# A change to a kernel

A Trainium2 kernel in raw Bass. Each change is traced through the code before it is run; then its result is given, and at the end why.

## The inputs

From the reference program:

~~~python
kernel_name = 'mk_perceiver_d2_seqx_r4_2c201e'
~~~

The reference program's inputs, by name, type and shape:

~~~text
x: float32 [1, 128, 256]
ctx_768: float32 [1, 12544, 192]
L0_xattn_Wq: float32 [256, 512]
L0_xattn_Wk: float32 [192, 512]
L0_xattn_Wv: float32 [192, 512]
L0_xattn_Wo: float32 [512, 256]
L0_xattn_bo: float32 [256]
L0_attn_Wq: float32 [256, 256]
L0_attn_Wk: float32 [256, 256]
L0_attn_Wv: float32 [256, 256]
L0_attn_Wo: float32 [256, 256]
L0_ffn_router_w: float32 [256, 16]
L0_ffn_router_b: float32 [16]
L0_ffn_w_gate: float32 [16, 256, 352]
L0_ffn_w_up: float32 [16, 256, 352]
L0_ffn_w_down: float32 [16, 352, 256]
L0_ffn_sw_gate: float32 [256, 352]
L0_ffn_sw_up: float32 [256, 352]
L0_ffn_sw_down: float32 [352, 256]
L1_xattn_Wq: float32 [256, 256]
L1_xattn_bq: float32 [256]
L1_xattn_Wk: float32 [192, 256]
L1_xattn_bk: float32 [256]
L1_xattn_Wv: float32 [192, 256]
L1_xattn_bv: float32 [256]
L1_xattn_Wo: float32 [256, 256]
L1_xattn_bo: float32 [256]
L1_attn_Wq: float32 [256, 256]
L1_attn_bq: float32 [256]
L1_attn_Wk: float32 [256, 256]
L1_attn_bk: float32 [256]
L1_attn_Wv: float32 [256, 256]
L1_attn_bv: float32 [256]
L1_attn_Wo: float32 [256, 256]
L1_attn_bo: float32 [256]
L1_attn_g1: float32 [256]
L1_attn_be1: float32 [256]
L1_attn_W1: float32 [256, 1024]
L1_attn_b1: float32 [1024]
L1_attn_W2: float32 [1024, 256]
L1_attn_b2: float32 [256]
L1_attn_g2: float32 [256]
L1_attn_be2: float32 [256]
L1_ffn_Wr: float32 [256, 8]
L1_ffn_W1: float32 [8, 256, 1024]
L1_ffn_b1: float32 [8, 1024]
L1_ffn_W2: float32 [8, 1024, 256]
L1_ffn_b2: float32 [8, 256]
~~~

## The kernel

This version passes the check below. Parts that the changes do not touch are left out, as marked.

~~~python
from contextlib import ExitStack
import numpy as np
import concourse.bass as bass
from concourse import mybir
F32 = mybir.dt.float32
F32R = mybir.dt.float32r
U32 = mybir.dt.uint32
BF16 = mybir.dt.bfloat16
ALU = mybir.AluOpType
ACT = mybir.ActivationFunctionType
AX = mybir.AxisListType.X
P = 128
D = 256
DK = 2
C = 192
CB = C - P
S = 12544
TILES = S // P
GT = 2
GROUPS = TILES // GT
GK = GT * P
RAW = 2 * GK
UNITS = 4
HEADS = (8, 16)
HD = (64, 16)
SLOTS = 2
F0 = 352
F0T = 3
E0 = 16
CAP = 20
# ... lines 31 to 33 left out
TOPK = 32
W1 = DK * F1T * P + F1T * D + F1T
QS = P + P + CB + 1
LOWEST = -3.0e38
def xq_offsets(layer):
    inner = HEADS[layer] * HD[layer]
    nb = inner // P
    at, o = {}, 0
    for name, n in ((("wq", DK * inner), ("wk", nb * QS)) if layer == 0 else
                    (("wq", DK * 512), ("wka", D), ("wkb", D), ("bk", D), ("bv", D), ("bq", UNITS))) + (
                    ("wva", inner), ("wvb", inner), ("wo", nb * D), ("bo", D)):
        at[name] = o
        o += n
    return at, o
XQ0, XQ0W = xq_offsets(0)
XQ1, XQ1W = xq_offsets(1)
CONST = {"ident": 0, "before": 128, "causal": 256, "mask2": 384, "mask8": 386, "iota": 394, "rb": 410, "rw": 426,
         "mask4": 458, "pick": 462}
CONSTW = 464
LA = {"wq": 0, "wk": 512, "wv": 1024, "wo": 1536}
LB = {"wq": 0, "wk": 512, "wv": 1024, "wo": 1536, "wr": 2048, "bqk": 2064, "bv": 2576, "bo": 2832,
      "g1": 3088, "be1": 3344, "b2": 3600, "g2": 3856, "be2": 4112, "b1": 4368}
LBW = 4376
FFW = DK * 1024 + F1T * D
def perceiver(nc, x_in, ctx_in, xq0_in, xq1_in, const_in, la_in, lb_in, ff_in, ex0_in, ex1_in, b2_in, k_mem, v_mem, out):
    with ExitStack() as stack:
        def sb(name, shape, dt=F32):
            return stack.enter_context(nc.sbuf_tensor(name, shape, dt))
        names = {}
        def sem(name):
            if name not in names:
                names[name] = stack.enter_context(nc.semaphore(name))
            return names[name]
        ps = stack.enter_context(nc.psum_tensor("ps", [P, 8, 512], F32))
# ... lines 68 to 71 left out
        t_e = [sb(f"t_e{s}", [CB + 2, GK], F32R) for s in range(SLOTS)]
        q_ha = sb("q_ha", [P, 2048], F32R)
# ... lines 74 to 76 left out
        q_le = sb("q_le", [CB + 1, 2048], F32R)
        kk = (q_la, q_b)
        ke = (q_he, sb("ke", [P, 1024], F32R))
# ... lines 80 to 84 left out
        ring = sb("ring", [P, 4 * W0])
        wa = sb("wa", [P, XQ0W])
        wx1 = sb("wx1", [P, XQ1W])
        cst = sb("cst", [P, CONSTW])
# ... lines 89 to 99 left out
        ones = sb("ones", [P, CB])
        x = sb("x", [P, D])
        xn = sb("xn", [P, D])
# ... lines 103 to 117 left out
        q_all = probs[:, 2048:4096]
# ... lines 119 to 122 left out
        def tile_buffer(layer, slot, j):
            return 2 * slot + j if layer == 0 else j
        def front_bank(layer, q):
            return q if layer == 0 else 4 * q
        def back_bank(layer, q):
            return 4 + q if layer == 0 else 2
        def unit_halves(tile, odd, rows=slice(0, CB)):
            return tile[rows, :].rearrange("p (b w k) -> p w b k", w=2, k=GK)[:, odd]
        def chain(eng, name):
            count = [0]
            def link(ins):
                count[0] += 1
                ins.then_inc(sem(name), 1)
                eng.wait_ge(sem(name), count[0])
            return link
        def ctx_count(phase, slot, g):
            per_phase = (GROUPS + 1) // 2 if slot == 0 else GROUPS // 2
            return 16 * (phase * per_phase + 1) + 8 * (g - slot)
        def kv_count(slot, g):
            return 16 + 8 * (g - slot)
        def groups(eng, body):
            body(0, 0, True)
            body(1, 1, True)
            with eng.Fori(1, GROUPS // 2) as i:
                body(2 * i, 0, False)
                body(2 * i + 1, 1, False)
            body(GROUPS - 1, 0, False)
        @block.sync
        def _(sp):
            sp.dma_start(x[:], x_in).then_inc(sem("x_loaded"), 16)
            sp.dma_start(cst[:], const_in).then_inc(sem("const_loaded"), 16)
            wk0 = XQ0["wk"]
            sp.dma_start(wa[:, 0:wk0], xq0_in[:, 0:wk0]).then_inc(sem("wq0_loaded"), 16)
            sp.dma_start(wa[:, wk0:XQ0W], xq0_in[:, wk0:XQ0W]).then_inc(sem("xq0_loaded"), 16)
            def load(layer, g, slot, first):
                if not first:
                    sp.wait_ge(sem(f"hi{layer}"), g - 1)
                sp.dma_start(raw[slot][:], ctx_in[g]).then_inc(sem(f"ctx{slot}"), 16)
            def load_all(g, slot, first):
                if not first:
                    sp.wait_ge(sem("split0"), g - 1)
                sp.dma_start(raw[slot][:], ctx_in[g]).then_inc(sem(f"ctx{slot}"), 16)
            def store_kv(g, slot):
                sp.wait_ge(sem("staged"), 2 * g + 2)
                at = slot * 1024
                sp.dma_start(v_mem[g], stage[:, at:at + 512]).then_inc(sem(f"kv_out{slot}"), 16)
                sp.dma_start(k_mem[g], stage[:, at + 512:at + 1024]).then_inc(sem(f"kv_out{slot}"), 16)
            def load_kv(g, slot, first):
                at = slot * 1024
                if not first:
                    sp.wait_ge(sem("kk"), g - 1)
                sp.dma_start(kv_sb[:, at + 512:at + 1024], k_mem[g]).then_inc(sem(f"k_in{slot}"), 16)
                if not first:
                    sp.wait_ge(sem("v_sb1"), (g - 1) * GT)
                sp.dma_start(kv_sb[:, at:at + 512], v_mem[g]).then_inc(sem(f"v_in{slot}"), 16)
            def max_row(layer):
                sp.wait_ge(sem("max_t"), layer + 1)
                sp.dma_start(scr[CB:CB + 1, 0:HEADS[layer] * P], m_t[0:HEADS[layer], :]).then_inc(sem("max_row"), 16)
# ... lines 181 to 215 left out
        def _(pool):
# ... lines 217 to 220 left out
            def load0(e, slot):
                pool.dma_start(ring[:, slot * W0:(slot + 1) * W0], ex0_in[e]).then_inc(sem(f"ring{slot}"), 16)
            for e in range(4):
                load0(e, e)
            one = ones[:, 0:1].to_broadcast([P, GK])
            def round_hi(g, slot, first):
                pool.wait_ge(sem(f"ctx{slot}"), ctx_count(0, slot, g))
                if not first:
                    pool.wait_ge(sem("s1b_0"), (g - 1) * GT * UNITS1[0])
                pool.tensor_tensor(t_e[slot][0:CB, :], raw[slot][0:CB, GK:2 * GK], one[0:CB], ALU.mult)
                pool.tensor_tensor(t_ha[slot][:], raw[slot][:, 0:GK], one, ALU.mult).then_inc(sem("hi0"), 1)
            def split_all(g, slot, first):
# ... lines 233 to 235 left out
                r = raw[slot]
                pool.tensor_tensor(t_e[slot][0:CB, :], r[0:CB, GK:2 * GK], one[0:CB], ALU.mult)
                pool.tensor_tensor(t_ha[slot][:], r[:, 0:GK], one, ALU.mult)
                pool.tensor_tensor(t_b[slot][:], r[:, GK:2 * GK], one, ALU.mult).then_inc(sem("part1"), 1)
                pool.wait_ge(sem("part1"), 2 * g + 1)
                pool.tensor_tensor(t_la[slot][:], r[:, 0:GK], t_ha[slot][:].bitcast(F32), ALU.subtract)\
                    .then_inc(sem("part1"), 1)
                pool.wait_ge(sem("part1"), 2 * g + 2)
                pool.tensor_tensor(t_b[slot][CB:P, :], r[CB:P, GK:2 * GK], t_b[slot][CB:P, :].bitcast(F32),
                                   ALU.subtract).then_inc(sem("hi1"), 1)
                pool.wait_ge(sem("hi1"), g + 1)
            pool.wait_ge(sem("ones"), 1)
            groups(pool, round_hi)
            pool.wait_ge(sem("x_done"), 1)
            pool.dma_start(wa[:, 0:FFW], ff_in).then_inc(sem("ff_loaded"), 16)
            pool.wait_ge(sem("x_done"), 2)
            pool.dma_start(wlb[:], lb_in).then_inc(sem("lb_loaded"), 16)
            with pool.Fori(0, 3) as i:
                for k in range(4):
                    pool.wait_ge(sem("down0"), 4 * i + k + 1)
                    load0(4 * i + k + 4, k)
            pool.wait_ge(sem("down0"), 13)
            load0(16, 0)
            pool.wait_ge(sem("down0"), E0 + 1)
            pool.dma_start(ring[:, 0:W1], ex1_in[0]).then_inc(sem("big0"), 16)
            pool.dma_start(ring[:, W1:2 * W1], ex1_in[1]).then_inc(sem("big1"), 16)
            pool.wait_ge(sem("split0"), GROUPS)
            pool.wait_ge(sem("pv0"), 2 * TILES)
            groups(pool, split_all)
            pool.wait_ge(sem("x_done"), 4)
            pool.dma_start(probs[:], ex1_in[2]).then_inc(sem("big2"), 16)
            pool.dma_start(wide[:], ex1_in[3]).then_inc(sem("big3"), 16)
            big = (ring[:, 0:W1], ring[:, W1:2 * W1], probs[:], wide[:])
            for e in range(4, E1):
                pool.wait_ge(sem("down1"), e - 3)
                pool.dma_start(big[e % 4], ex1_in[e]).then_inc(sem(f"big{e % 4}"), 16)
        @block.scalar
        def _(act):
            def root(n):
                act.wait_ge(sem("var"), n + 1)
                act.activation(stat[:, n, 9:10], stat[:, n, 8:9], ACT.Sqrt).then_inc(sem("std"), 1)
            def keep_half(layer, t, q, first):
                units, depth = UNITS1[layer], DEPTH1[layer]
                if not first:
                    act.wait_ge(sem(f"run{layer}"), t - depth + 1)
                for u in range(units):
                    act.wait_ge(sem(f"s1b_{layer}"), t * units + u + 1)
                    c = (q * units + u) * 512
                    act.copy(half16[:, c:c + 512], ps[:, back_bank(layer, q) + u, :]).then_inc(sem(f"half{layer}"), 1)
            def exps(layer, t, j, first):
                units = HEADS[layer] // 4
                if layer == 0:
                    act.wait_ge(sem("v_psum0"), t + 1)
                    if not first:
                        act.wait_ge(sem("pv0"), (t - 1) * units)
                    act.copy(v_sb[j][:], ps[:, v_bank[j], :]).then_inc(sem("v_sb0"), 1)
                    if not first:
                        act.wait_ge(sem("lsum"), t - 1)
# ... lines 294 to 300 left out
            def keep_keys(g, slot, first):
                act.wait_ge(sem("k1"), g + 1)
                if not first:
                    act.wait_ge(sem("s1b_1"), (g - 1) * GT * UNITS1[1])
                act.copy(ke[slot][:, 0:512], ps[:, 6, :]).then_inc(sem("keys1"), 1)
                if not first:
                    act.wait_ge(sem(f"kv_out{slot}"), 2 * kv_count(slot, g - 2))
                act.copy(stage[:, slot * 1024 + 512:(slot + 1) * 1024], ps[:, 6, :]).then_inc(sem("staged"), 1)
            def keep_values(g, slot):
                act.wait_ge(sem("v1"), g + 1)
                act.copy(stage[:, slot * 1024:slot * 1024 + 512], ps[:, 7, :]).then_inc(sem("staged"), 1)
            def pass1(layer):
                def body(g, slot, first, last=False):
                    if layer == 1 and not last:
                        keep_keys(g + 1, 1 - slot, first and slot == 0)
                    for j in range(GT):
                        q = tile_buffer(layer, slot, j)
                        keep_half(layer, g * GT + j, q, first and (slot == 0 or layer == 0))
                        if layer == 1 and j == 0 and not last:
                            keep_values(g + 1, 1 - slot)
                if layer == 1:
                    keep_keys(0, 0, True)
                    keep_values(0, 0)
                body(0, 0, True)
                body(1, 1, True)
                with act.Fori(1, GROUPS // 2) as i:
                    body(2 * i, 0, False)
                    body(2 * i + 1, 1, False)
                body(GROUPS - 1, 0, False, True)
            def pass2(layer):
                def body(g, slot, first):
                    for j in range(GT):
                        exps(layer, g * GT + j, j, first and slot == 0)
                groups(act, body)
            def cross(layer):
                root(3 * layer)
                pass1(layer)
                pass2(layer)
            cross(0)
            root(1)
            for c in range(4):
                act.wait_ge(sem("logit_a"), c + 1)
                act.activation(run[:, c * 512:(c + 1) * 512], run[:, c * 512:(c + 1) * 512], ACT.Exp)\
                   .then_inc(sem("prob_a"), 1)
            for c in range(4):
                act.wait_ge(sem("pt_psum"), c + 1)
                act.copy(scr[:, c * 512:(c + 1) * 512], ps[:, 2 + c, :]).then_inc(sem("pt"), 1)
            root(2)
            act.wait_ge(sem("logit_r"), 1)
            act.activation(sm[:, 16:32], sm[:, 0:16], ACT.Exp).then_inc(sem("prob_r"), 1)
            def silu(e, par):
                act.wait_ge(sem("up0"), e + 1)
                if not (isinstance(e, int) and e < 2):
                    act.wait_ge(sem("hid0"), e - 1)
                act.activation(probs[:, par * 1024:par * 1024 + 384], ps[:, par, 0:384], ACT.Silu)\
                   .then_inc(sem("silu"), 1)
# ... lines 357 to 377 left out
            act.activation(sm[:, 16:24], sm[:, 0:8], ACT.Exp).then_inc(sem("prob_r"), 1)
            big = (ring[:, 0:W1], ring[:, W1:2 * W1], probs[:], wide[:])
            for e in range(E1):
                act.wait_ge(sem("up1"), e + 1)
# ... lines 382 to 389 left out
        def _(pe):
            def turn_x(n, k, src):
                pe.wait_ge(sem("xn"), n + 1)
                pe.transpose(ps[:, 7, 0:128], src[:, 0:128], ident)
                pe.transpose(ps[:, 7, 128:256], src[:, 128:256], ident).then_inc(sem("xt_psum"), 1)
                pe.wait_ge(sem("xt"), k + 1)
            def mm(o, l, r, k, n, **more):
                return pe.matmul(o, l, r, start=(k == 0), stop=(k == n - 1), **more)
            def fold():
                pe.wait_ge(sem("wq0_loaded"), 16)
                inner = HEADS[0] * HD[0]
                for b in range(4):
                    for k in range(DK):
                        c = XQ0["wq"] + k * inner + b * P
                        last = mm(ps[:, 0, b * P:(b + 1) * P], wa[:, c:c + P], xt[:, k * P:(k + 1) * P], k, DK)
                last.then_inc(sem("q_psum"), 1)
                pe.wait_ge(sem("q_diag"), 1)
                pe.wait_ge(sem("xq0_loaded"), 16)
                for c in range(2):
                    for part, (o, m) in enumerate(((0, P), (P, P), (2 * P, CB + 1))):
                        for b in range(2 * c, 2 * c + 2):
                            last = mm(ps[0:m, 1 + 3 * c + part, (b % 2) * 256:(b % 2) * 256 + 256],
                                      wa[:, XQ0["wk"] + b * QS + o:XQ0["wk"] + b * QS + o + m],
                                      scr[:, b * 256:(b + 1) * 256], 0, 1)
                    last.then_inc(sem("q_folded"), 1)
                pe.wait_ge(sem("q_chunk"), 2)
            def queries1():
                pe.wait_ge(sem("xq1_loaded"), 16)
                for u in range(UNITS):
                    for k in range(DK):
                        c = XQ1["wq"] + k * 512 + u * P
                        last = mm(ps[:, 0, u * P:(u + 1) * P], wx1[:, c:c + P], xt[:, k * P:(k + 1) * P], k, DK)
                last.then_inc(sem("q_psum"), 1)
# ... lines 423 to 436 left out
            def values1(g, slot, first):
                if not first:
                    pe.wait_ge(sem("staged"), 2 * g)
                for j in range(GT):
                    ks = slice(j * P, (j + 1) * P)
                    o = ps[:, 7, j * D:(j + 1) * D]
                    mm(o, t_ha[slot][:, ks], wv_ha[:, 0:D], 0, 5)
                    mm(o, t_ha[slot][:, ks], wv_la[:, 0:D], 1, 5)
                    mm(o, t_la[slot][:, ks], wv_ha[:, 0:D], 2, 5)
                    mm(o, t_b[slot][:, ks], wv_hb[:, 0:D], 3, 5)
                    last = mm(o, t_b[slot][0:CB, ks], wv_lb[:, 0:D], 4, 5)
                last.then_inc(sem("v1"), 1)
            def cross(layer):
# ... lines 450 to 503 left out
                def turn_lanes(heads, bank):
                    for n, h in enumerate(heads):
                        last = pe.transpose(ps[:, bank + n // 4, (n % 4) * P:(n % 4 + 1) * P],
                                            run[:, h * P:(h + 1) * P], ident)
                    return last
                pe.wait_ge(sem(f"front{layer}"), TILES)
                turn_lanes(range(heads // 2), (2, 6)[layer]).then_inc(sem("lanes_f"), 1)
                pe.wait_ge(sem("lanes"), layer + 1)
                turn_lanes(range(heads // 2, heads), (3, 0)[layer]).then_inc(sem("lanes_t"), 1)
                pe.wait_ge(sem("max_q"), layer + 1)
                pe.transpose(ps[0:heads, 4, 0:P], sm[:, 0:heads], ident).then_inc(sem("max_psum"), 1)
                def values(t, j, slot, skip):
                    if not skip:
                        pe.wait_ge(sem("v_sb0"), t - 1)
                    ks = slice(j * P, (j + 1) * P)
                    o = ps[:, v_bank[j], :]
                    mm(o, t_ha[slot][:, ks], wv_ha[:], 0, 5)
                    mm(o, t_ha[slot][:, ks], wv_la[:], 1, 5)
                    mm(o, t_la[slot][:, ks], wv_ha[:], 2, 5)
                    mm(o, t_b[slot][:, ks], wv_hb[:], 3, 5)
                    mm(o, t_b[slot][0:CB, ks], wv_lb[:], 4, 5).then_inc(sem("v_psum0"), 1)
                def scores2(t, j, slot, u, skip):
# ... lines 526 to 528 left out
                    ks = slice(j * P, (j + 1) * P)
                    cs = slice(u * 512, (u + 1) * 512)
                    o = ps[:, s_bank[layer][u], :]
                    if layer == 0:
                        mm(o, t_ha[slot][:, ks], q_ha[:, cs], 0, 5)
                        mm(o, t_ha[slot][:, ks], q_la[:, cs], 1, 5)
                        mm(o, t_la[slot][:, ks], q_ha[:, cs], 2, 5)
                        mm(o, t_b[slot][:, ks], q_b[:, cs], 3, 5)
                        if skip and u == 0:
                            pe.wait_ge(sem("shift"), 1)
                        last = mm(o, t_e[slot][0:CB + 1, ks], q_le[:, cs], 4, 5)
                    else:
                        us = slice(u * GK + j * P, u * GK + (j + 1) * P)
                        mm(o, kk[slot][:, us], q_ha[:, cs], 0, 2)
                        if skip and u == 0:
                            pe.wait_ge(sem("shift"), 2)
                        last = mm(o, ke[slot][0:CB + 1, us], q_le[:, cs], 1, 2)
                    last.then_inc(sem(f"s2_{layer}"), 1)
                def products(t, j, slot, u, start, stop):
                    pe.wait_ge(sem(f"exp{layer}"), t * units2 + u + 1)
                    if u == 0:
                        pe.wait_ge(sem(f"v_sb{layer}"), t + 1)
                    for k in range(4):
                        h = 4 * u + k
                        e = probs[:, j * 2048 + h * P:j * 2048 + (h + 1) * P]
                        if layer == 0:
                            last = pe.matmul(ps[64 * (k % 2):64 * (k % 2) + 64, 4, (h // 2) * P:(h // 2 + 1) * P],
                                             v_sb[j][:, h * 64:(h + 1) * 64], e,
                                             start=(start and h < 2), stop=stop, skip_group_check=True)
                        else:
                            last = pe.matmul(ps[32 * k:32 * k + 32, 4, u * P:(u + 1) * P], v_sb[j][:, h * 32:(h + 1) * 32],
                                             e, start=(start and u == 0), stop=stop, skip_group_check=True)
                    last.then_inc(sem(f"pv{layer}"), 1)
                def step(g, slot, j, first=False, last=False):
                    t = g * GT + j
                    ns, nj = (slot, 1) if j == 0 else (1 - slot, 0)
                    if j == 1 and not last:
                        pe.wait_ge(sem("split0" if layer == 0 else "kk"), g + 2)
                    if layer == 0 and not last:
                        values(t + 1, nj, ns, first and slot == 0 and j == 0)
                    for u in range(units2):
                        if not last:
                            scores2(t + 1, nj, ns, u, False)
                    for u in range(units2):
                        products(t, j, slot, u, first and slot == 0 and j == 0, last)
                def pair(g, slot, first):
                    step(g, slot, 0, first)
                    step(g, slot, 1, first)
                pe.wait_ge(sem("split0" if layer == 0 else "kk"), 1)
                if layer == 0:
                    values(0, 0, 0, True)
                for u in range(units2):
                    scores2(0, 0, 0, u, True)
                pair(0, 0, True)
                pair(1, 1, True)
                with pe.Fori(1, GROUPS // 2) as i:
                    pair(2 * i, 0, False)
                    pair(2 * i + 1, 1, False)
                step(GROUPS - 1, 0, 0)
                step(GROUPS - 1, 0, 1, last=True)
            cross(0)
            pe.wait_ge(sem("lsum"), TILES)
            for h in range(8):
                last = pe.matmul(ps[64 * (h % 2):64 * (h % 2) + 64, 5, (h // 2) * P:(h // 2 + 1) * P], ones[:],
                                 run[:, h * P:(h + 1) * P], start=(h < 2), stop=True, skip_group_check=True)
            last.then_inc(sem("den_psum"), 1)
            pe.wait_ge(sem("ot"), 1)
            for b in range(4):
                last = mm(ps[:, 6, 0:D], qt[:, b * P:(b + 1) * P], wa[:, XQ0["wo"] + b * D:XQ0["wo"] + (b + 1) * D], b, 4)
            last.then_inc(sem("y"), 1)
            turn_x(1, 1, xn)
            pe.wait_ge(sem("la_loaded"), 16)
            for i, name in enumerate(("wq", "wk")):
                for b in range(2):
                    for k in range(DK):
                        c = LA[name] + k * D + b * P
# ... lines 605 to 622 left out
            def project(n, src, w, at):
                pe.wait_ge(sem("head_out"), n + 1)
                pe.transpose(ps[:, 7, 0:128], src[:, 0:128], ident)
                pe.transpose(ps[:, 7, 128:256], src[:, 128:256], ident).then_inc(sem("head_t_psum"), 1)
                pe.wait_ge(sem("head_t"), n + 1)
                for k in range(DK):
                    last = mm(ps[:, 5, 0:D], xt[:, k * P:(k + 1) * P], w[:, at + k * D:at + (k + 1) * D], k, DK)
                last.then_inc(sem("y"), 1)
            project(0, yb, wlb, LA["wo"])
            turn_x(2, 2, xn)
            for k in range(DK):
                last = mm(ps[:, 6, 0:E0], xt[:, k * P:(k + 1) * P], cst[:, CONST["rw"] + k * E0:CONST["rw"] + (k + 1) * E0], k, DK)
            last.then_inc(sem("router"), 1)
            def up0(e, slot, par):
                first = isinstance(e, int)
                pe.wait_ge(sem(f"ring{slot}"), 16 * (e // 4 + 1) if first else 4 * (e - slot) + 16)
                if not (first and e < 2):
                    pe.wait_ge(sem("hid0"), e - 1)
                w = ring[:, slot * W0:(slot + 1) * W0]
                for i in range(2):
                    for m in range(F0T):
                        for k in range(DK):
                            c = (i * DK + k) * F0T * P + m * P
                            last = mm(ps[:, 2 * i + par, m * P:(m + 1) * P], w[:, c:c + P], xt[:, k * P:(k + 1) * P], k, DK)
                last.then_inc(sem("up0"), 1)
            def down0(e, slot, par):
                pe.wait_ge(sem("hid0"), e + 1)
                if not (isinstance(e, int) and e < 2):
                    pe.wait_ge(sem("acc0"), e - 1)
                w = ring[:, slot * W0 + 4 * F0T * P:(slot + 1) * W0]
                for m in range(F0T):
                    last = mm(ps[:, 4 + par, 0:D], probs[:, 2048 + par * 1024 + m * P:2048 + par * 1024 + (m + 1) * P],
                              w[:, m * D:(m + 1) * D], m, F0T)
                last.then_inc(sem("down0"), 1)
            up0(0, 0, 0)
            pe.wait_ge(sem("chosen"), 1)
# ... lines 659 to 712 left out
            def up1(e):
                pe.wait_ge(sem(f"big{e % 4}"), 16 * (e // 4 + 1))
                if e >= 2:
                    pe.wait_ge(sem("gelu1"), e - 1)
                for m in range(F1T):
                    for k in range(DK):
                        c = k * F1T * P + m * P
                        last = mm(ps[:, 2 * (e % 2) + m // 4, (m % 4) * P:(m % 4 + 1) * P], big[e % 4][:, c:c + P],
                                  xt[:, k * P:(k + 1) * P], k, DK)
                last.then_inc(sem("up1"), 1)
            def down1(e):
                pe.wait_ge(sem("gelu1"), e + 1)
                if e >= 2:
                    pe.wait_ge(sem("acc1"), e - 1)
                for m in range(F1T):
                    c = DK * F1T * P + m * D
                    last = mm(ps[:, 4 + e % 2, 0:D], wa[:, (e % 2) * 1024 + m * P:(e % 2) * 1024 + (m + 1) * P],
                              big[e % 4][:, c:c + D], m, F1T)
                last.then_inc(sem("down1"), 1)
# ... lines 732 to 744 left out
        def _(dve):
            link = chain(dve, "dve_step")
            dve.wait_ge(sem("x_loaded"), 16)
            def norm(n, src, dst, eps, scale=None, shift=None):
                link(dve.bn_stats(stat[:, n, 0:6], src[:]))
                link(dve.bn_aggr(stat[:, n, 6:8], stat[:, n, 0:6]))
                dve.tensor_scalar(stat[:, n, 8:9], stat[:, n, 7:8], eps, None, ALU.add).then_inc(sem("var"), 1)
                dve.wait_ge(sem("std"), n + 1)
                link(dve.reciprocal(stat[:, n, 10:11], stat[:, n, 9:10]))
                last = dve.tensor_scalar(dst[:], src[:], stat[:, n, 6:7], stat[:, n, 10:11], ALU.subtract, ALU.mult)
                if scale is not None:
                    link(last)
                    link(dve.tensor_tensor(dst[:], dst[:], scale, ALU.mult))
                    last = dve.tensor_tensor(dst[:], dst[:], shift, ALU.add)
                last.then_inc(sem("xn"), 1)
                dve.wait_ge(sem("xn"), n + 1)
            def take_xt(k):
                dve.wait_ge(sem("xt_psum"), k + 1)
                dve.tensor_copy(xt[:], ps[:, 7, 0:D]).then_inc(sem("xt"), 1)
            def spread(ap, n):
                return ap.unsqueeze(2).to_broadcast([P, ap.shape[1], n])
            def fold():
                dve.wait_ge(sem("q_psum"), 1)
                link(dve.tensor_scalar(qt[:], ps[:, 0, :], float(HD[0]) ** -0.5, None, ALU.mult))
                for b in range(4):
                    last = dve.tensor_tensor(
                        scr[:, b * 2 * P:(b + 1) * 2 * P].rearrange("p (h q) -> p h q", h=2),
                        qt[:, b * P:(b + 1) * P].unsqueeze(1).to_broadcast([P, 2, P]),
                        spread(cst[:, CONST["mask2"]:CONST["mask2"] + 2], P), ALU.mult)
                last.then_inc(sem("q_diag"), 1)
                for c in range(2):
                    dve.wait_ge(sem("q_folded"), c + 1)
                    b = 1 + 3 * c
                    cs = slice(c * 512, (c + 1) * 512)
                    dve.tensor_copy(q_ha[:, cs], ps[:, b, :])
                    dve.tensor_copy(q_b[:, cs], ps[:, b + 1, :])
                    link(dve.tensor_copy(q_he[0:CB + 1, cs], ps[0:CB + 1, b + 2, :]))
                    dve.tensor_tensor(q_la[:, cs], ps[:, b, :], q_ha[:, cs].bitcast(F32), ALU.subtract)
                    dve.tensor_tensor(q_le[0:CB, cs], ps[0:CB, b + 2, :], q_he[0:CB, cs].bitcast(F32), ALU.subtract)\
                       .then_inc(sem("q_chunk"), 1)
            def queries1():
# ... lines 786 to 789 left out
                for u in range(UNITS):
                    last = dve.tensor_tensor(
                        q_all[:, u * 512:(u + 1) * 512].rearrange("p (h q) -> p h q", h=4),
                        qt[:, u * P:(u + 1) * P].unsqueeze(1).to_broadcast([P, 4, P]),
                        spread(cst[:, CONST["mask4"]:CONST["mask4"] + 4], P), ALU.mult)
                link(last)
                for b, q in enumerate((q_la, q_b)):
                    dve.tensor_copy(q[0:CB, 0:512], q_all[0:CB, b * 1024:b * 1024 + 512])
                    last = dve.tensor_copy(q[CB:P, 512:1024], q_all[CB:P, b * 1024 + 512:(b + 1) * 1024])
                last.then_inc(sem("q_diag"), 1)
            def clear1():
                for q in (q_la, q_b):
                    dve.memset(q[CB:P, 0:512].bitcast(F32), 0.0)
                    dve.memset(q[0:CB, 512:1024].bitcast(F32), 0.0)
                for i in range(2):
                    link(dve.memset(v_sb[i][:], 0.0))
                    link(dve.memset(v_sb[i][:].rearrange("p (h w) -> p h w", w=32)[:, :, 16:17], 1.0))
                clear_maxima(1)
            def clear_maxima(layer):
                half = HEADS[layer] * 64
                dve.memset(run[:, 0:half], LOWEST)
                link(dve.memset(half16[:, 2048:2048 + half], LOWEST))
            def value_his(n, va, vb):
                link(dve.tensor_copy(wv_ha[:, 0:n], va))
                link(dve.tensor_copy(wv_hb[:, 0:n], vb))
            def value_los(n, va, vb):
                link(dve.tensor_tensor(wv_la[:, 0:n], va, wv_ha[:, 0:n].bitcast(F32), ALU.subtract))
                link(dve.tensor_tensor(wv_lb[:, 0:n], vb[0:CB, :], wv_hb[0:CB, 0:n].bitcast(F32), ALU.subtract))
            def key_parts():
# ... lines 819 to 823 left out
                link(dve.tensor_copy(wk_he[0:CB, :], kb[0:CB, :]))
                link(dve.tensor_tensor(wk_la[:], ka, wk_ha[:].bitcast(F32), ALU.subtract))
                link(dve.tensor_tensor(wk_le[0:CB, :], kb[0:CB, :], wk_he[0:CB, :].bitcast(F32), ALU.subtract))
                link(dve.tensor_copy(wk_he[two, :], bk))
                link(dve.tensor_tensor(yb[two, 0:D], bk, wk_he[two, :].bitcast(F32), ALU.subtract))
                link(dve.tensor_scalar(yb[two, 0:D], yb[two, 0:D], cst[two, CONST["pick"] + 1:CONST["pick"] + 2], None, ALU.mult))
                link(dve.scalar_tensor_tensor(wk_le[two, :], wk_he[two, :].bitcast(F32),
                                              cst[two, CONST["pick"]:CONST["pick"] + 1], yb[two, 0:D], ALU.mult, ALU.add))
                link(dve.tensor_copy(wk_he[two, :], wk_le[two, :].bitcast(F32)))
            def cross(layer):
# ... lines 834 to 838 left out
                if layer == 0:
                    fold()
                else:
                    queries1()
                run16 = half16[:, 2048:2048 + half]
# ... lines 844 to 851 left out
                        b = front_bank(layer, q)
                        dve.tensor_tensor(r, ps[:, b:b + half // 512, :].rearrange("p b n -> p (b n)"), r, ALU.max)\
                           .then_inc(sem(f"front{layer}"), 1)
                        dve.wait_ge(sem(f"half{layer}"), (t + 1) * UNITS1[layer])
                        if not (first and slot == 0 and j == 0):
                            dve.wait_ge(sem(f"run{layer}"), t)
                        dve.tensor_tensor(run16, half16[:, q * half:(q + 1) * half], run16, ALU.max)\
                           .then_inc(sem(f"run{layer}"), 1)
                groups(dve, maxima)
                dve.wait_ge(sem(f"run{layer}"), TILES)
                dve.tensor_copy(run[:, half:2 * half], run16).then_inc(sem("lanes"), 1)
                if layer == 0:
                    va, vb = wa[:, XQ0["wva"]:XQ0["wva"] + 512], wa[:, XQ0["wvb"]:XQ0["wvb"] + 512]
                    value_his(512, va, vb)
                else:
                    for s in range(SLOTS):
                        dve.memset(ke[s][CB:CB + 1, :].bitcast(F32), 1.0)
                    link(dve.tensor_copy(q_ha[:], q_all))
                for name, bank, at in (("lanes_f", (2, 6)[layer], 0), ("lanes_t", (3, 0)[layer], heads // 2)):
                    dve.wait_ge(sem(name), layer + 1)
                    last = dve.tensor_reduce(sm[:, at:at + heads // 2],
                                             ps[:, bank:bank + heads // 8, :].rearrange("p b (h n) -> p (b h) n", n=P),
                                             AX, ALU.max)
                    if at == 0:
                        link(last)
                last.then_inc(sem("max_q"), 1)
                dve.wait_ge(sem("max_psum"), layer + 1)
                dve.tensor_copy(m_t[0:heads, :], ps[0:heads, 4, 0:P]).then_inc(sem("max_t"), 1)
                if layer == 0:
                    value_los(512, va, vb)
                else:
                    link(dve.tensor_tensor(q_le[0:CB, :], q_all[0:CB, :], q_ha[0:CB, :].bitcast(F32), ALU.subtract))
                def split(g, slot, first):
                    dve.wait_ge(sem(f"ctx{slot}"), ctx_count(1, slot, g))
                    if not first:
                        dve.wait_ge(sem("v_psum0"), (g - 1) * GT)
                        dve.wait_ge(sem("s2_0"), (g - 1) * GT * units2)
                    r = raw[slot]
                    dve.tensor_copy(t_ha[slot][:], r[:, 0:GK])
                    dve.tensor_copy(t_e[slot][0:CB, :], r[0:CB, GK:2 * GK])
                    dve.tensor_copy(t_b[slot][:], r[:, GK:2 * GK]).then_inc(sem("part0"), 1)
                    dve.wait_ge(sem("part0"), g + 1)
                    dve.tensor_tensor(t_la[slot][:], r[:, 0:GK], t_ha[slot][:].bitcast(F32), ALU.subtract)
                    dve.tensor_tensor(t_b[slot][CB:P, :], r[CB:P, GK:2 * GK], t_b[slot][CB:P, :].bitcast(F32),
                                      ALU.subtract).then_inc(sem("split0"), 1)
                def keep_values(g, slot, j, first):
                    if j == 0:
                        dve.wait_ge(sem(f"v_in{slot}"), kv_count(slot, g))
                    t = g * GT + j
                    if not first:
                        dve.wait_ge(sem("pv1"), (t - 1) * units2)
                    v = kv_sb[:, slot * 1024 + j * D:slot * 1024 + (j + 1) * D]
                    dve.tensor_copy(v_sb[j][:].rearrange("p (h w) -> p h w", w=32)[:, :, 0:16],
                                    v.rearrange("p (h d) -> p h d", h=16)).then_inc(sem("v_sb1"), 1)
                def keep_keys(g, slot, first):
# ... lines 907 to 915 left out
                    for w in range(2):
                        dve.tensor_tensor(unit_halves(kk[slot], w, at[1 - w]), keys[w],
                                          unit_halves(kk[slot], w, at[w]).bitcast(F32), ALU.subtract)
                    dve.tensor_copy(unit_halves(ke[slot], 0), unit_halves(kk[slot], 0, at[0]).bitcast(F32))
                    dve.tensor_copy(unit_halves(ke[slot], 1), unit_halves(kk[slot], 1, at[1]).bitcast(F32))\
                       .then_inc(sem("kk"), 1)
                def sum_lanes(t, j, first):
                    dve.wait_ge(sem("exp0"), (t + 1) * units2)
                    e = probs[:, j * 2048:j * 2048 + 1024]
                    if first:
                        dve.tensor_copy(run[:, 0:1024], e).then_inc(sem("lsum"), 1)
                    else:
                        dve.wait_ge(sem("lsum"), t)
                        dve.tensor_tensor(run[:, 0:1024], run[:, 0:1024], e, ALU.add).then_inc(sem("lsum"), 1)
                def tile(g, slot, j, first):
                    if layer == 0:
                        sum_lanes(g * GT + j, j, first and j == 0)
                    else:
                        keep_values(g, slot, j, first)
                def body(g, slot, first, last=False):
                    start = first and slot == 0
                    tile(g, slot, 0, start)
                    if not last:
                        (split if layer == 0 else keep_keys)(g + 1, 1 - slot, start)
                    tile(g, slot, 1, start)
                (split if layer == 0 else keep_keys)(0, 0, True)
                dve.wait_ge(sem("max_row"), 16 * (layer + 1))
                if layer == 0:
                    dve.tensor_tensor(q_le[CB:CB + 1, 0:1024], q_he[CB:CB + 1, :].bitcast(F32),
                                      scr[CB:CB + 1, 0:1024], ALU.subtract).then_inc(sem("shift"), 1)
                else:
                    dve.tensor_scalar(q_le[CB:CB + 1, :], scr[CB:CB + 1, :], -1.0, None, ALU.mult).then_inc(sem("shift"), 1)
                body(0, 0, True)
                body(1, 1, True)
                with dve.Fori(1, GROUPS // 2) as i:
                    body(2 * i, 0, False)
                    body(2 * i + 1, 1, False)
                body(GROUPS - 1, 0, False, True)
                dve.wait_ge(sem(f"pv{layer}"), TILES * units2)
            def add_y(n, bank, bias):
                dve.wait_ge(sem("y"), n + 1)
                link(dve.tensor_tensor(ya[:], ps[:, bank, 0:D], bias, ALU.add))
                dve.tensor_tensor(x[:], x[:], ya[:], ALU.add).then_inc(sem("x_done"), 1)
            def head_t(n):
                dve.wait_ge(sem("head_t_psum"), n + 1)
                dve.tensor_copy(xt[:], ps[:, 7, 0:D]).then_inc(sem("head_t"), 1)
            for s in range(SLOTS):
                link(dve.memset(t_e[s][CB:CB + 2, :].bitcast(F32), 1.0))
            dve.memset(ones[:], 1.0).then_inc(sem("ones"), 1)
            dve.wait_ge(sem("const_loaded"), 16)
            clear_maxima(0)
            cross(0)
            dve.wait_ge(sem("den_psum"), 1)
            link(dve.reciprocal(probs[:, 0:512], ps[:, 5, :]))
            dve.tensor_tensor(qt[:], ps[:, 4, :], probs[:, 0:512], ALU.mult).then_inc(sem("ot"), 1)
            add_y(0, 6, wa[:, XQ0["bo"]:XQ0["bo"] + D])
            dve.wait_ge(sem("x_done"), 1)
            norm(1, x, xn, 1e-5)
            take_xt(1)
            dve.wait_ge(sem("qkv_psum"), 1)
            link(dve.tensor_scalar(qt[:, 0:D], ps[:, 0, 0:D], 0.25, None, ALU.mult))
            link(dve.tensor_copy(qt[:, D:2 * D], ps[:, 0, D:2 * D]))
            link(dve.tensor_copy(ya[:], ps[:, 1, 0:D]))
            for b in range(2):
                last = dve.tensor_tensor(probs[:, b * 1024:(b + 1) * 1024].rearrange("p (h q) -> p h q", h=8),
                                         qt[:, D + b * P:D + (b + 1) * P].unsqueeze(1).to_broadcast([P, 8, P]),
# ... lines 982 to 989 left out
            for c in range(4):
# ... lines 991 to 993 left out
                link(dve.tensor_reduce(sm[:, 4 * c:4 * c + 4], r4, AX, ALU.max))
                dve.tensor_tensor(r4, r4, spread(sm[:, 4 * c:4 * c + 4], P), ALU.subtract).then_inc(sem("logit_a"), 1)
            dve.wait_ge(sem("prob_a"), 4)
            link(dve.tensor_reduce(sm[:, 16:32], run3, AX, ALU.add))
# ... lines 998 to 1005 left out
            def softmax_small(n, width, bias):
# ... lines 1007 to 1012 left out
                link(dve.tensor_reduce(sm[:, 48:49], lg, AX, ALU.max))
                dve.tensor_scalar(lg, lg, sm[:, 48:49], None, ALU.subtract).then_inc(sem("logit_r"), 1)
                dve.wait_ge(sem("prob_r"), n + 1)
                link(dve.tensor_reduce(sm[:, 49:50], sm[:, 16:16 + width], AX, ALU.add))
# ... lines 1017 to 1039 left out
            def hidden0(e, par):
                dve.wait_ge(sem("silu"), e + 1)
                if not (isinstance(e, int) and e < 2):
                    dve.wait_ge(sem("down0"), e - 1)
                dve.tensor_tensor(probs[:, 2048 + par * 1024:2048 + par * 1024 + 384], ps[:, 2 + par, 0:384],
                                  probs[:, par * 1024:par * 1024 + 384], ALU.mult).then_inc(sem("hid0"), 1)
            def sum0(e, par):
                dve.wait_ge(sem("down0"), e + 1)
                if isinstance(e, int) and e == 0:
                    dve.tensor_tensor(ya[:], ps[:, 4, 0:D], xn[:], ALU.add).then_inc(sem("acc0"), 1)
                    return
                dve.wait_ge(sem("acc0"), e)
                w = sm[:, 175 + e:176 + e] if isinstance(e, int) else sm[:, bass.ds(e + 175, 1)]
                dve.scalar_tensor_tensor(ya[:], ps[:, 4 + par, 0:D], w, ya[:], ALU.mult, ALU.add)\
                   .then_inc(sem("acc0"), 1)
# ... lines 1055 to 1063 left out
            sum0(E0, 0)
            dve.wait_ge(sem("acc0"), E0 + 1)
            dve.tensor_tensor(x[:], x[:], ya[:], ALU.add).then_inc(sem("x_done"), 1)
            dve.wait_ge(sem("x_done"), 3)
# ... lines 1068 to 1078 left out
            def lb(name, n=D):
                return wlb[:, LB[name]:LB[name] + n]
# ... lines 1081 to 1139 left out
def tiles(w, n=P):
    k = w.shape[0] // n
    return w.reshape(k, n, w.shape[1]).transpose(1, 0, 2).reshape(n, -1)
def rows(v):
    return np.broadcast_to(np.asarray(v).reshape(1, -1), (P, np.asarray(v).size))
def twice(w):
    u = w.reshape(w.shape[0], UNITS, 1, CB)
    return np.broadcast_to(u, (w.shape[0], UNITS, 2, CB)).reshape(w.shape[0], -1)
def xq0_pack(wq, wk, wv, wo, bo):
    nb = wq.shape[1] // P
    kt = wk.T.reshape(nb, P, C)
    kt = np.concatenate([kt[:, :, 0:P], kt[:, :, P:], kt[:, :, P:], kt[:, :, P:], np.zeros((nb, P, 1), wk.dtype)], 2)
    return np.concatenate([tiles(wq), kt.transpose(1, 0, 2).reshape(P, -1), wv[0:P], np.concatenate([wv[P:], wv[P:]], 0),
                           tiles(wo), rows(bo)], 1)
def xq1_pack(wq, wk, wv, wo, bo, bq, bk, bv):
    return np.concatenate([tiles(twice(wq)), wk[0:P], np.concatenate([wk[P:], wk[P:]], 0), rows(bk),
                           rows(bv), twice(bq.reshape(1, -1)).reshape(UNITS, P).T, wv[0:P],
                           np.concatenate([wv[P:], wv[P:]], 0), tiles(wo), rows(bo)], 1)
def constants():
    p = np.arange(P)
    f = np.float32
    return (np.eye(P, dtype=f), (p[:, None] < p[None, :]).astype(f),
            np.where(p[None, :] > p[:, None], f(-1e30), f(0)).astype(f),
            (p[:, None] // 64 == np.arange(2)[None, :]).astype(f),
            (p[:, None] // 16 == np.arange(8)[None, :]).astype(f),
            np.broadcast_to(np.arange(E0, dtype=f)[None, :], (P, E0))), (
            (p[:, None] % 64 // 16 == np.arange(4)[None, :]).astype(f),
            (p[:, None] == CB + np.arange(2)[None, :]).astype(f))
def kernel(**inputs):
# ... lines 1169 to 1176 left out
    def wide_f(w):
        return np.concatenate([w, np.zeros((*w.shape[:-1], F0T * P - F0), w.dtype)], -1)
    def expert0(g, u, d):
        dp = np.concatenate([d, np.zeros((F0T * P - F0, D), d.dtype)], 0)
        return np.concatenate([tiles(wide_f(g)), tiles(wide_f(u)), tiles(dp)], 1)
# ... lines 1182 to 1204 left out
    for name, v in arrays.items():
        v = np.ascontiguousarray(v)
        given[name] = v
        aps.append(nc.dram_tensor(name, v.shape, mybir.dt.from_np(v.dtype), kind="ExternalInput").ap())
    out = nc.dram_tensor("out", (P, D), F32, kind="ExternalOutput").ap()
    k_mem = nc.dram_tensor("k_mem", (GROUPS, P, 2 * GK), F32).ap()
    v_mem = nc.dram_tensor("v_mem", (GROUPS, P, 2 * GK), F32).ap()
# ... lines 1212 to 1215 left out
~~~

## The check

Each version is built for the chip and then run in the instruction-level simulator with its race detector on. The run must end, and the outputs must be finite and agree with the reference within bounds. A version can fail by a data race, a semaphore race, a deadlock, NaN or inf, wrong values, a read of memory that it has not written, or a refusal by the build. The simulator fills memory that was never written with NaN and refuses most reads of bytes that still belong to an earlier tile.

## Change 1, to the kernel above

~~~diff
--- before.py
+++ after.py
@@ -256,12 +256,16 @@
                     load0(4 * i + k + 4, k)
             pool.wait_ge(sem("down0"), 13)
             load0(16, 0)
-            pool.wait_ge(sem("down0"), E0 + 1)
-            pool.dma_start(ring[:, 0:W1], ex1_in[0]).then_inc(sem("big0"), 16)
-            pool.dma_start(ring[:, W1:2 * W1], ex1_in[1]).then_inc(sem("big1"), 16)
             pool.wait_ge(sem("split0"), GROUPS)
             pool.wait_ge(sem("pv0"), 2 * TILES)
             groups(pool, split_all)
+            pool.wait_ge(sem("lanes"), 2)
+            for s in range(SLOTS):
+                pool.memset(ke[s][CB:CB + 1, :].bitcast(F32), 1.0).then_inc(sem("ke_ones"), 1)
+            pool.wait_ge(sem("down0"), E0 + 1)
+            pool.wait_ge(sem("shift"), 2)
+            pool.dma_start(ring[:, 0:W1], ex1_in[0]).then_inc(sem("big0"), 16)
+            pool.dma_start(ring[:, W1:2 * W1], ex1_in[1]).then_inc(sem("big1"), 16)
             pool.wait_ge(sem("x_done"), 4)
             pool.dma_start(probs[:], ex1_in[2]).then_inc(sem("big2"), 16)
             pool.dma_start(wide[:], ex1_in[3]).then_inc(sem("big3"), 16)
@@ -335,6 +339,8 @@
             def cross(layer):
                 root(3 * layer)
                 pass1(layer)
+                if layer == 1:
+                    act.copy(q_ha[:], q_all).then_inc(sem("q_hi"), 1)
                 pass2(layer)
             cross(0)
             root(1)
@@ -541,6 +547,7 @@
                         us = slice(u * GK + j * P, u * GK + (j + 1) * P)
                         mm(o, kk[slot][:, us], q_ha[:, cs], 0, 2)
                         if skip and u == 0:
+                            pe.wait_ge(sem("ke_ones"), 2)
                             pe.wait_ge(sem("shift"), 2)
                         last = mm(o, ke[slot][0:CB + 1, us], q_le[:, cs], 1, 2)
                     last.then_inc(sem(f"s2_{layer}"), 1)
@@ -764,6 +771,11 @@
             def spread(ap, n):
                 return ap.unsqueeze(2).to_broadcast([P, ap.shape[1], n])
             def fold():
+                for s in range(SLOTS):
+                    link(dve.memset(t_e[s][CB:CB + 2, :].bitcast(F32), 1.0))
+                dve.memset(ones[:], 1.0).then_inc(sem("ones"), 1)
+                clear_maxima(0)
+                dve.wait_ge(sem("const_loaded"), 16)
                 dve.wait_ge(sem("q_psum"), 1)
                 link(dve.tensor_scalar(qt[:], ps[:, 0, :], float(HD[0]) ** -0.5, None, ALU.mult))
                 for b in range(4):
@@ -864,9 +876,8 @@
                     va, vb = wa[:, XQ0["wva"]:XQ0["wva"] + 512], wa[:, XQ0["wvb"]:XQ0["wvb"] + 512]
                     value_his(512, va, vb)
                 else:
-                    for s in range(SLOTS):
-                        dve.memset(ke[s][CB:CB + 1, :].bitcast(F32), 1.0)
-                    link(dve.tensor_copy(q_ha[:], q_all))
+                    dve.wait_ge(sem("q_hi"), 1)
+                    link(dve.tensor_tensor(q_le[0:CB, :], q_all[0:CB, :], q_ha[0:CB, :].bitcast(F32), ALU.subtract))
                 for name, bank, at in (("lanes_f", (2, 6)[layer], 0), ("lanes_t", (3, 0)[layer], heads // 2)):
                     dve.wait_ge(sem(name), layer + 1)
                     last = dve.tensor_reduce(sm[:, at:at + heads // 2],
@@ -879,8 +890,6 @@
                 dve.tensor_copy(m_t[0:heads, :], ps[0:heads, 4, 0:P]).then_inc(sem("max_t"), 1)
                 if layer == 0:
                     value_los(512, va, vb)
-                else:
-                    link(dve.tensor_tensor(q_le[0:CB, :], q_all[0:CB, :], q_ha[0:CB, :].bitcast(F32), ALU.subtract))
                 def split(g, slot, first):
                     dve.wait_ge(sem(f"ctx{slot}"), ctx_count(1, slot, g))
                     if not first:
@@ -959,11 +968,6 @@
             def head_t(n):
                 dve.wait_ge(sem("head_t_psum"), n + 1)
                 dve.tensor_copy(xt[:], ps[:, 7, 0:D]).then_inc(sem("head_t"), 1)
-            for s in range(SLOTS):
-                link(dve.memset(t_e[s][CB:CB + 2, :].bitcast(F32), 1.0))
-            dve.memset(ones[:], 1.0).then_inc(sem("ones"), 1)
-            dve.wait_ge(sem("const_loaded"), 16)
-            clear_maxima(0)
             cross(0)
             dve.wait_ge(sem("den_psum"), 1)
             link(dve.reciprocal(probs[:, 0:512], ps[:, 5, :]))
~~~

### Trace

1. The hunks, in order.
- Pool tail: the `down0` wait and the two ring DMAs (`big0`, `big1`) move behind `groups(pool, split_all)`. In between come a wait on `lanes` 2, two memsets of row 64 of `ke[s]` (new semaphore `ke_ones`), and a wait on `shift` 2.
- Scalar `cross`: for layer 1, `act.copy(q_ha[:], q_all)` increments the new `q_hi`.
- PE `scores2`: a wait on `ke_ones` 2 before the `shift` wait.
- DVE `fold`: receives the `t_e` memsets, `ones`, `clear_maxima(0)` and the `const_loaded` wait.
- DVE `cross`: the `ke` memsets and `q_ha` copy go. A `q_hi` wait and the `q_le` subtraction take their place, and the subtraction leaves its later position.
- DVE top level: the five lines now in `fold` disappear.

2. Pool order. Could the later ring load close a cycle? `lanes` reaches 2 when DVE ends pass 1 of layer 1, which needs `hi1` from `split_all`, now earlier in Pool's stream. `shift` 2 needs `max_row`, `max_t` and `keep_keys(0, 0, True)`, none of which reads `big0` in printed lines. PE's `up1(0)` waits for `big0` 16, after `cross(1)`. `down0` 17 still precedes the DMA. The chain is acyclic. `split_all` may now start at `down0` 13 instead of 17, but its printed operands are `raw`, `t_*` and `one`, not the ring. Its first three lines are left out.

3. `ke` row 64. Pass 1 writes `ke[slot][:, 0:512]` on Scalar, all partitions, and PE reads it. The order is PE `s1b_1`, Scalar `half1`, DVE `run1` = 98, DVE `lanes` 2, Pool memset. Old reads and writes are therefore finished. DVE's printed pass-2 writes use `rows=slice(0, CB)`, partitions 0..63, so row 64 is not shared. PE's first read of row 64 follows `pe.wait_ge(sem("ke_ones"), 2)`, and slot 1 is read later on the same queue. Both increments come from Pool and the only wait is for their full total, so no mix of producers arises. A GpSimd memset of SBUF is legal.

4. `q_ha` on Scalar. Is `q_all` written before that copy? DVE writes it, links, then increments `q_diag`. PE's pass-1 results feed `s1b_1`, which Scalar waits on in `keep_half`. The first printed PE read of the new `q_ha` is `mm(o, kk[slot][:, us], q_ha[:, cs], 0, 2)`, issued before the `shift` wait. It is still behind PE's `max_q` 2 wait, and DVE reaches `max_q` only after `dve.wait_ge(sem("q_hi"), 1)`. That closes the read. Older printed PE reads of `q_ha` belong to layer 0's `scores2`; `scores1` is left out.

5. `q_all` is `probs[:, 2048:4096]`, which Scalar overwrites with exponentials for j = 1. DVE's subtraction is linked before `shift` 2, PE waits for that, and the exponentials need `s2_1`. The earlier `q_le` write also follows `run1` = 98, with layer 0's readers finished. Removing the later link loses nothing, since the subtraction carries its own.

6. Memsets inside `fold`. Pool's `round_hi` waits for `ones` 1, which follows the two linked `t_e` memsets, so rows 64..65 are ready before `hi0`. `clear_maxima(0)` precedes the maxima in DVE order and ends in a link. Pool merely starts later. `chain` counts at build time in the new order, so its totals remain consistent.

7. The moved wait `dve.wait_ge(sem("const_loaded"), 16)` covered more than DVE's `mask2` read. Before the change it preceded everything in DVE's `cross(0)`, including the norm whose last instruction increments `xn`. Who consumes that? PE's `turn_x`: `pe.wait_ge(sem("xn"), n + 1)` and then `pe.transpose(ps[:, 7, 0:128], src[:, 0:128], ident)`. The name `ident` matches entry `"ident": 0` of `cst`; its definition is not printed. So the old chain was const DMA → DVE → `xn` → PE.

8. Does the first transpose really come before `fold`? `fold` on DVE waits for `q_psum` 1. PE increments that after multiplying by `xt`, and DVE fills `xt` in `take_xt` only after `xt_psum`, incremented by the transpose. DVE therefore has to run norm 0 and `take_xt` before `fold`'s `q_psum` wait; as `fold` contains neither, they stand in the left-out head of `cross`, ahead of `fold()`. The new `const_loaded` wait is hence behind the transpose that needs `ident`.

9. Does PE wait for the constants itself? Its block opens with `def turn_x`, and its top level enters `cross(0)` directly after the last `step`; no wait stands at either place. PE's `fold` waits only for `wq0_loaded` and `xq0_loaded`. The head of PE's `cross` is left out, so a wait there cannot be excluded, yet no printed line supplies one.

10. Could DMA order help? `x` and `cst` are both issued from SP, x first. The Trainium skill's DMA page says completion is not FIFO per issuing engine and that only the full semaphore count shows the data landed. `x_loaded` 16 therefore says nothing about `cst`, a later transfer of 128 × 464 × 4 = 237,568 bytes. On the printed lines the DMA write of `cst[:, 0:128]` and PE's read of it are unordered.

11. Weighing. The `ke`, `q_ha`, `q_le` and ring moves each close on a quoted wait. The remaining fault is the lost const → `xn` ordering, met almost at the kernel's start on every schedule unless an unprinted PE wait restores it. The forecast is a data race on the identity matrix, between its load and the first transpose.

Verdict before the run: it fails with a data race (chance of passing: 38 in 100).

### Result

The version failed with a data race.

~~~text
RaceCondition: Single-core race (core 0)
READ(cst) without proper synchronization with prior op WRITE(cst) that updates const_loaded to 16, but this READ only waited on const_loaded >= 0. The prior op is SDMA packets on HWDGE queue of SP (qSPDynamicHW) engines 0,1,2,3,4,5,6,7,8,9,10,11,12,13,14,15 (#1 on engine 0).
Prior Instruction I-53 :  SP DMACopy out=[dt.float32@cst_set:[[464, 128], [1, 464]]] in=[dt.float32@const_in_set:[[464, 128], [1, 464]]] queue=qSPDynamicHW mode=Copy oob_is_err=True cce_op=AluOpType.bypass single_packet=False ant_dge_precooked=True  update:S[const_loaded]+=16
Current Instruction I-1175 :  PE Matmult wait:S[xn]>=1 out=[dt.float32@ps_set+3584:[[4096, 128], [1, 128]]] in=[dt.float32@cst_set:[[464, 128], [1, 128]], dt.float32@xn_set:[[256, 128], [1, 128]]] start_tensor_calc=True stop_tensor_calc=True is_transpose=True tile_size=(128, 128) tile_position=(0, 0) 
~~~

## Trying a fix

Steps 7 to 10 already found this fault. The prior write I-53 is SP's load of `cst`, which raises `const_loaded` to 16; the read I-1175 is the PE transpose taking `ident` from `cst[:, 0:128]`, holding only `xn` >= 1. PE needs its own wait for 16, placed ahead of `cross(0)`.

~~~diff
--- before.py
+++ after.py
@@ -594,4 +594,5 @@
                 step(GROUPS - 1, 0, 0)
                 step(GROUPS - 1, 0, 1, last=True)
+            pe.wait_ge(sem("const_loaded"), 16)
             cross(0)
             pe.wait_ge(sem("lsum"), TILES)
~~~

The wait precedes every PE instruction of `cross(0)`, and all later transposes follow on the same queue. SP issues the load unconditionally and nothing else printed raises `const_loaded`, so 16 is reached and no cycle arises. DVE keeps its own wait before `mask2`, and norm 0 stays free of the constants. The run stopped near the start, so a fault in the layer 1 moves could still be hidden, though their quoted waits close on recount. Chance of passing: 87 in 100.

The patched version passed the check.

The run confirms that PE's own wait removes the reported race and that the version then passes with the change's other hunks kept; the patched version was not run on a chip. It does not prove any of those hunks alone. The patch cures the fault and takes back no line of the change; what it gives up is any PE work in `cross(0)` ahead of the constants. The same wait inside `turn_x`, before its first transpose, is another place to mend it. The try's sentence that PE needs its own wait is too strict: DVE's wait put back ahead of norm 0 would order the transpose through `xn` again, but it would take back that part of the change.

## Why change 1 failed

The deciding rule, from the Trainium skill's DMA page, is that only the full completion count shows that data has landed. Before the change, DVE's wait at top level ahead of `cross(0)` met it, and PE inherited that order through `xn`. On a chip the transpose could likewise read an identity not yet landed; how often is not run.

The trace in hindsight. The forecast was right, and by the real cause. Steps 7 and 8 decided it, and step 10 rightly refused DMA order; its 128 × 464 × 4 = 237,568 bytes recounts. TILES = 98 in steps 3 and 5 also holds (12544 / 128).

One sentence of step 9 is false as written: PE's `fold` does not wait only for `wq0_loaded` and `xq0_loaded`, it also waits for `q_diag` and `q_chunk`. Both of those waits come after the first transpose, so the conclusion stands. Step 8 inferred the place of norm 0 and `take_xt` in the left-out head of `cross`, and step 9 left open an unprinted PE wait. The message settles that norm 0 raised `xn` without the constants and that PE had no such wait; the place of `take_xt` rests on step 8's argument.

The closings of the `ke`, `q_ha`, `q_le` and ring moves agree with the patched version passing with those moves kept, in the simulator.

To carry over. When a wait is moved later on one engine, list what other engines read or write under its protection through semaphores which that engine increments between the old place and the new one, and check that each such access is still ordered after what the wait counted, by a wait of its own or through another semaphore.
